# Causal sixteen-head attention between two gated, token-mixed feed-forward steps

A Trainium2 kernel in raw Bass, and a series of changes to it. Each change is traced through the code, then its result is given.

The kernel walks eight pairs of heads with `over_pairs`: the first and last pair are unrolled and the six between run two per trip of a `Fori`. For each pair `body` steps through 40 units of key block and query chunk: the tensor engine writes scores into banks 0 to 2, the scalar engine takes exponentials into `prob`, and `weighted` accumulates values in banks 3 and 4, while the vector and GPSIMD engines sum the weights into `part`. Pieces of a separate score product feed row maxima for later chunks, and `SIDE`, `DVE_SIDE` and `MAXIMA` give the units at which projections, row-maximum transposes, sums and output products run, mostly through bank 7, `misc`. The start lists run the first feed-forward, norms and projections, and the `END` and `LAST` lists the second feed-forward. All ordering between engines is by counting semaphores, whose targets for the pairs' work `Pair.count` derives from the pair number and an index.

## The inputs

The reference program's inputs, by name, type and shape:

~~~text
L0_attn_x_q: float32 [1, 2048, 128]
L0_attn_w_q: float32 [16, 64, 128]
L0_attn_w_k: float32 [16, 64, 128]
L0_attn_w_v: float32 [16, 64, 128]
L0_attn_w_o: float32 [1024, 128]
L0_ffn_W_r: float32 [128, 128]
L0_ffn_W_k: float32 [128, 128]
L0_ffn_W_v: float32 [128, 128]
L0_ffn_mu_r: float32 [128]
L0_ffn_mu_k: float32 [128]
~~~

## The kernel

This version passes the check below. Parts that the changes do not touch are left out, as marked.

~~~python
import numpy as np
import concourse.bass as bass
from concourse import mybir
from contextlib import ExitStack
C = 128
T = 2048
H = 16
D = 64
PAIRS = H // 2
CH = 512
NC = T // CH
TB = 128
BPC = CH // TB
NT = T // TB
EPS = 1e-5
SCALE = D ** -0.5
POOL_FROM = 320
UNITS = [(c, j, max(0, j - BPC * c) * TB) for c in range(NC) for j in range(BPC * (c + 1))]
NU = len(UNITS)
LAST = [UNITS.index((c, BPC * (c + 1) - 1, CH - TB)) for c in range(NC)]
PIECES = [(c, b, a, k) for c in range(NC) for b in range(BPC) for a in range(2) for k in range(c + 1)]
NM = len(PIECES)
LEAD = 42
NP = 4
ST_RING = 3
KH, KL, QH, QL = range(4)
PROJ, MROW, SUMS, OUTP, RECIP, NORM = "proj", "mrow", "sums", "outp", "recip", "norm"
SIDE = {1: (SUMS, -1, 3, 0), 4: (MROW, 0, 2, 0), 5: (PROJ, 1, 0, 0), 6: (PROJ, 1, 0, 1),
        8: (PROJ, 1, 0, 2), 9: (OUTP, -1, 3, 0), 10: (SUMS, 0, 0, 0), 11: (PROJ, 1, 1, 0),
        12: (PROJ, 1, 1, 1), 14: (PROJ, 1, 1, 2), 15: (PROJ, 1, 2, 0), 16: (PROJ, 1, 2, 1),
        17: (OUTP, 0, 0, 0), 18: (SUMS, 0, 1, 0), 20: (MROW, 0, 3, 0), 21: (PROJ, 1, 2, 2),
        24: (MROW, 1, 0, 0), 25: (OUTP, 0, 1, 0), 26: (SUMS, 0, 2, 0), 29: (PROJ, 1, 3, 0),
        30: (PROJ, 1, 3, 1), 32: (PROJ, 1, 3, 2), 33: (OUTP, 0, 2, 0), 34: (MROW, 1, 1, 0)}
DVE_SIDE = {3: (RECIP, -1, 3, 0), 7: (NORM, -1, 3, 0), 12: (RECIP, 0, 0, 0), 15: (NORM, 0, 0, 0),
            20: (RECIP, 0, 1, 0), 23: (NORM, 0, 1, 0), 28: (RECIP, 0, 2, 0), 31: (NORM, 0, 2, 0)}
MAXIMA = {3: (2, 0), 19: (3, 0), 23: (0, 1), 31: (1, 1)}
LEAD_0 = 24
SIDE_0 = {u: s for u, s in SIDE.items() if s[1] >= 0 and s[:3] != (MROW, 0, 2)}
SIDE_0.update({1: (PROJ, 0, 3, 0), 2: (PROJ, 0, 3, 1), 3: (PROJ, 0, 3, 2), 9: (MROW, 0, 2, 0)})
MAXIMA_0 = {8: (2, 0), 19: (3, 0), 23: (0, 1), 31: (1, 1)}
def slots_of(p, steps, first=None):
    if p.i is None and p.n == 0:
        return first or {u: s for u, s in steps.items() if s[1] >= 0}
    if p.i is None:
        return {u: s for u, s in steps.items() if s[1] < 1}
    return steps
def split_slot(p):
    return 4 if p.i is None and p.n == 0 else 2
def pieces_in(p, u):
    def before(u):
        return min(LEAD_0 + 3 * u, LEAD + 2 * u) if p.i is None and p.n == 0 else LEAD + 2 * u
    return [(p, g) if g < NM else (p.ahead(1), g - NM) for g in range(before(u), before(u + 1))
            if g < NM or p.i is not None or p.n == 0]
PE_START = [("mean", 0), ("mean", 1), ("mean", 2), ("mean", 3), ("var", 0), ("var", 1), ("spread", 0),
            ("var", 2), ("spread", 1), ("var", 3), ("spread", 2), ("spread", 3), ("mixed", 0),
            ("mixed", 1), ("value", 0), ("mixed", 2), ("value", 1), ("mean", 4), ("mixed", 3),
            ("value", 2), ("mean", 5), ("var", 4), ("value", 3), ("spread", 4), ("var", 5),
            ("mean", 6), ("spread", 5), ("proj", 0, 0), ("var", 6), ("mean", 7), ("proj", 0, 1),
            ("spread", 6), ("var", 7), ("spread", 7), ("proj", 0, 2), ("proj", 1, 0), ("proj", 1, 1),
            ("proj", 1, 2), ("proj", 2, 0), ("max", 0, 4), ("proj", 2, 1), ("max", 4, 8),
            ("proj", 2, 2), ("max", 8, 12), ("mrow", 0), ("max", 12, 24), ("mrow", 1)]
ACT_START = [("square", 0), ("square", 1), ("square", 2), ("square", 3), ("deviation", 0),
             ("deviation", 1), ("deviation", 2), ("previous", 0), ("deviation", 3), ("previous", 1),
             ("weights",), ("nonlinear", 0), ("previous", 2), ("nonlinear", 1), ("previous", 3),
             ("nonlinear", 2), ("square", 4), ("nonlinear", 3), ("deviation", 4), ("square", 5),
             ("high", 0), ("deviation", 5), ("square", 6), ("proj", 0, 0), ("deviation", 6),
             ("high", 1), ("square", 7), ("proj", 0, 1), ("deviation", 7), ("high", 2),
             ("high", 3), ("proj", 0, 2), ("proj", 1, 0), ("proj", 1, 1), ("proj", 1, 2),
             ("proj", 2, 0), ("proj", 2, 1), ("proj", 2, 2), ("mrow", 0), ("mrow", 1)]
DVE_START = [("center", 0), ("center", 1), ("center", 2), ("center", 3), ("inverse", 0),
             ("inverse", 1), ("scale", 0), ("inverse", 2), ("scale", 1), ("mix", 0), ("inverse", 3),
             ("scale", 2), ("mix", 1), ("scale", 3), ("weights",), ("mix", 2), ("update", 0),
             ("mix", 3), ("update", 1), ("center", 4), ("update", 2), ("center", 5), ("inverse", 4),
             ("update", 3), ("scale", 4), ("inverse", 5), ("center", 6), ("low", 0), ("scale", 5),
             ("inverse", 6), ("proj", 0, 0), ("center", 7), ("low", 1), ("proj", 0, 1), ("scale", 6),
             ("inverse", 7), ("scale", 7), ("low", 2), ("low", 3), ("proj", 1, 0),
             ("proj", 1, 1), ("proj", 2, 0), ("max", 0, 4), ("proj", 2, 1), ("max", 4, 8),
             ("neg", 0), ("max", 8, 24), ("neg", 1)]
HALF = CH // 2
PE_LAST = [("mean", 0), ("mean", 1), ("var", 0), ("var", 1), ("spread", 0), ("spread", 1),
           ("mixed", 0), ("mixed", 1), ("value", 0), ("value", 1)]
ACT_LAST = [("square", 0), ("square", 1), ("deviation", 0), ("deviation", 1), ("previous", 0),
            ("previous", 1), ("nonlinear", 0), ("nonlinear", 1)]
DVE_LAST = [("center", 0), ("center", 1), ("inverse", 0), ("inverse", 1), ("scale", 0), ("scale", 1),
            ("mix", 0), ("mix", 1), ("update", 0), ("update", 1)]
END_FIRST = {0: 20, 1: 27, 2: 34}
PE_END = {0: ("mean",), 1: ("var",), 2: ("spread",), 4: ("mixed",), 5: ("value",)}
ACT_END = {1: ("deviation",), 4: ("gate",)}
DVE_END = {0: ("center", "square"), 1: ("inverse",), 2: ("scale", "previous", "mix"),
           4: ("relu2",), 5: ("update",)}
def end_steps(steps, u):
    return [(name, c) for c, u0 in END_FIRST.items() for name in steps.get(u - u0, ())]
class Pair:
    def __init__(self, n, i=None, eng=None, bases=None):
        self.n, self.i, self.eng, self.bases = n, i, eng, bases
    def ahead(self, k):
        return Pair(self.n + k, self.i, self.eng, self.bases)
    def parity(self):
        return self.n % 2
    def count(self, sem, per_pair, index, each=1):
        fixed = (per_pair * self.n + index + 1) * each
        if self.i is None:
            return fixed
        if sem.name not in self.bases:
            self.bases[sem.name] = self.eng.snap(self.i * (2 * per_pair * each))
        return self.bases[sem.name] + fixed
def wait(eng, sem, pair, per_pair, index, each=1):
    n = pair.count(sem, per_pair, index, each)
    if not (isinstance(n, int) and n <= 0):
        eng.wait_ge(sem, n)
def over_pairs(nc, eng, body):
    body(Pair(0))
    with eng.Fori(0, (PAIRS - 2) // 2) as i:
        bases = {}
        body(Pair(1, i, eng, bases))
        body(Pair(2, i, eng, bases))
    body(Pair(PAIRS - 1))
def macaron_kernel(nc, x_t, w_qkv, w_o, w_r, w_k, w_v, mu_r, mu_k, out_t):
    f32, f32r, bf16 = mybir.dt.float32, mybir.dt.float32r, mybir.dt.bfloat16
    ALU, ACT, AX = mybir.AluOpType, mybir.ActivationFunctionType, mybir.AxisListType
    ctx = ExitStack()
    with ctx:
        def sb(name, shape, dt=f32):
            return ctx.enter_context(nc.sbuf_tensor(name, shape, dt))
        def sem(name):
            return ctx.enter_context(nc.semaphore(name))
# ... lines 127 to 167 left out
        def piece_of(flat, n):
            return flat[:, n * CH:(n + 1) * CH]
        def span(i):
            if i < 3 * NC - 1:
                return chunk(i % NC), slice(0, CH)
            h = i - (3 * NC - 1)
            return (slice((NC - 1) * CH + h * HALF, (NC - 1) * CH + (h + 1) * HALF),
                    slice(h * HALF, (h + 1) * HALF))
        def norm_of(i):
            return i if i < NC else i + NC
        def xc(i):
            return piece_of(pflat, i % NC) if i < 2 * NC else piece_of(hflat, 0)
        def sq(i):
            return piece_of(pflat, 4 + i % 2) if i < 2 * NC else piece_of(hflat, 1)
        def mixed(i, n):
            if i >= NC:
                return piece_of(hflat, 2 + n)
            return piece_of(pflat, 6 + n) if i % 2 == 0 else (lrow, yraw)[n][:, :]
        def gate_of(i):
            return piece_of(aflat, i % 2) if i < NC else piece_of(lflat, 0)
        def act_of(i):
            return piece_of(aflat, 2 + i % 2) if i < NC else piece_of(lflat, 1)
        def relu_of(i):
            return rb[:, :] if i < NC else piece_of(lflat, 3)
        def gated(i):
            return yn[:, :] if i < NC else piece_of(lflat, 2)
        ps = ctx.enter_context(nc.psum_tensor("ps", [128, 8, CH], f32))
        misc = ps[:, 7, :]
        def bank_of(kind, p, c, k):
            early = kind == PROJ and p.i is None and p.n == 0 and c < NC - 1
            return ps[:, 4, :] if early and (3 * c + k) % 2 else misc
        def max_bank(p, g):
            early = p.i is None and p.n == 0 and g < LEAD_0
            return ((5, 6, 0, 1)[g % 4], 4) if early else (5 + g % 2, 2)
        def norm_bank(i):
            return i % NC if i < 2 * NC else 5 if i < 3 * NC else 0
        def mix_bank(i, n):
            return 4 + n if i < NC else 6 - n if i < 2 * NC else 1 - n
        def value_bank(i):
            return 6 if i < 2 * NC else 1
# ... lines 208 to 227 left out
        def chunk(c):
            return slice(c * CH, (c + 1) * CH)
        def slot_of(u):
            return u % NP
        def st_bank(tile):
            return tile % ST_RING
        @block.sync
        def _(sp):
# ... lines 236 to 244 left out
            def operands(p, c):
                s, par = c % 2, p.parity()
                wait(sp, s_hv, p, 12, 3 * c + 1)
                wait(sp, s_lo, p, 8, 2 * c + 1)
                wait(sp, s_st, p.ahead(-2), 2 * NU, 2 * NU - 1)
                wait(sp, s_st, p.ahead(-1), 2 * NU, 2 * LAST[c] + 1)
                key, query = par * NC + c, 2 * NC + c
                both = slice(key, query + 1, query - key)
# ... lines 253 to 259 left out
            def row_max(p, c):
                wait(sp, s_mr, p, NC, c)
                sp.dma_start(terms2[64:65, 2 * NC + c, :, :].rearrange("o a t -> o (a t)")
                             .rearrange("o (r t) -> o r t", t=TB).bitcast(f32),
                             mrow[:, :].bitcast(f32)).then_inc(d_m, 16)
            def spread(p, c):
                wait(sp, s_lr, p, NC, c)
# ... lines 267 to 287 left out
            def body(p):
# ... lines 289 to 304 left out
                if more:
                    wait(sp, s_op, p.ahead(-1), NC, NC - 1)
                    sp.dma_start(wo[:, nxt.parity(), :],
                                 w_o.rearrange("(n r) c -> n r c", r=128)[bass.ds(first, 1), :, :]
# ... lines 309 to 328 left out
        def _(pe):
            def normal(step, i):
                xs, own = span(i)
                blocks = (own.stop - own.start) // TB
                if step == "mean":
# ... lines 334 to 337 left out
                    else:
                        pe.wait_ge(s_xa, NC * (PAIRS - 1) + i - 2 * NC + 1)
                        if i == 2 * NC:
                            pe.wait_ge(s_rd, NM * PAIRS)
                        else:
                            pe.wait_ge(f_x, min(i - NC, 2 * NC - 1))
# ... lines 344 to 379 left out
            def bank_free(bank):
                before = [t for t in tasks if bank_of(*t).offset == bank.offset]
                if before:
                    tasks.remove(before[0])
                    kind, p, c, k = before[0]
                    if kind == PROJ:
                        if k < 2:
                            wait(pe, s_lo, p, 8, 2 * c + k)
                        else:
                            wait(pe, s_hv, p, 12, 3 * c + 2)
                    else:
                        wait(pe, {MROW: s_mr, SUMS: s_lr, OUTP: s_xa}[kind], p, NC, c)
            def task(kind, p, c, k):
                bank = bank_of(kind, p, c, k)
                bank_free(bank)
                tasks.append((kind, p, c, k))
                if kind == PROJ:
                    if p.i is None and p.n == 0 and k == 0:
                        pe.wait_ge(l_hi, c + 1)
                        pe.wait_ge(l_lo, c + 1)
                    if c == 0 and k == 0:
                        wait(pe, s_wl, p, 1, 0)
                    if k < 2:
                        for n, (w, xx) in enumerate(((wh, xh), (wl, xh), (wh, xl))):
                            mm = pe.matmul(bank[:, :], w[:, k * 128:(k + 1) * 128], xx[:, chunk(c)],
                                           start=n == 0, stop=n == 2)
                    else:
                        for b in range(BPC):
                            t = BPC * c + b
                            for n, (w, xx) in enumerate(((wh, xh), (wl, xh), (wh, xl))):
                                mm = pe.matmul(bank[:, b * TB:(b + 1) * TB], xx[:, t * TB:(t + 1) * TB],
                                               w[:, 256:384], start=n == 0, stop=n == 2)
                    mm.then_inc(s_pj, 1)
                elif kind == MROW:
                    wait(pe, s_nm, p, NC, c)
                    pe.transpose(misc[0:8, 0:128], neg[:, c % 2, :], ident[:, :]).then_inc(s_mt, 1)
                elif kind == SUMS:
                    wait(pe, s_ac, p, NU, LAST[c])
                    wait(pe, s_pa, p, NU, LAST[c])
                    for a in range(2):
                        mm = pe.matmul(misc[D * a:D * a + D, :], ones[:, :], part[:, c % 2, a, :],
                                       start=True, stop=True)
                    mm.then_inc(s_sum, 1)
                else:
                    wait(pe, s_yn, p, NC, c)
                    wait(pe, d_wo, p, 1, 0, 16)
                    pe.matmul(misc[:, :], wo[:, p.parity(), :], yn[:, :], start=True, stop=True)\
                        .then_inc(s_op, 1)
            def piece(p, g):
                c, b, a, k = PIECES[g]
                number, back = max_bank(p, g)
                wait(pe, s_rd, p, NM, g - back)
                if (b, a, k) == (0, 0, 0):
                    wait(pe, d_a[c], p, 1, 0, 96)
                width = CH if k < c else (b + 1) * TB
                bank = ps[:, number, :]
                mm = pe.matmul(bank[:, 0:width], terms1[:, 2 * NC + c, a, b * TB:(b + 1) * TB],
                               terms1[:, p.parity() * NC + k, a, 0:width], start=True, stop=k < c)
                if k == c:
                    mm = pe.matmul(bank[:, width - TB:width], identb[:, :], above[:, :],
                                   start=False, stop=True)
                mm.then_inc(s_mx, 1)
            def scores(p, u, a):
                c, j, off = UNITS[u]
                n = 2 * u + a
                if j == 0 and a == 0:
                    wait(pe, d_m, p, NC, c, 16)
                wait(pe, s_ex, p, 2 * NU, n - ST_RING if n >= ST_RING else n - 2)
                bank = ps[:, st_bank(n), :]
                blk = slice(j % BPC * TB, (j % BPC + 1) * TB)
                pe.matmul(bank[:, off:CH], terms1[:, p.parity() * NC + j // BPC, a, blk],
                          terms1[:, 2 * NC + c, a, off:CH], start=True, stop=False)
                pe.matmul(bank[:, off:CH], terms2[:, p.parity() * NC + j // BPC, a, blk],
                          terms2[:, 2 * NC + c, a, off:CH], start=False, stop=True).then_inc(s_st, 1)
            def weighted(p, u):
                c, j, off = UNITS[u]
                if j == 0:
                    wait(pe, s_yr, p, NC, c - 2)
                    wait(pe, s_hv, p, 12, 3 * c + 2)
                wait(pe, s_ex, p, 2 * NU, 2 * u + 1)
                if j >= BPC * c:
                    wait(pe, s_mk, p, NT, BPC * c + j % BPC)
                for a in range(2):
                    mm = pe.matmul(ps[D * a:D * a + D, 3 + c % 2, off:CH],
                                   vals[:, p.parity() * NT + j, D * a:D * a + D],
                                   prob[:, slot_of(u), a, off:CH],
                                   start=j == 0, stop=u == LAST[c])
                mm.then_inc(s_pv, 1)
            zero = Pair(0)
            pe.wait_ge(s_set, 5)
            for what, *rest in PE_START:
                if what in ("mean", "var", "spread"):
                    normal(what, rest[0])
                elif what in ("mixed", "value"):
                    if rest[0] == 0 and what == "mixed":
                        pe.wait_ge(d_c, 48)
                    feed_forward(what, rest[0])
                elif what == "max":
                    if rest[0] == 0:
                        pe.wait_ge(f_x, NC)
                    for g in range(*rest):
                        piece(zero, g)
                elif what == "proj":
                    task(PROJ, zero, *rest)
                else:
                    task(MROW, zero, rest[0], 0)
            pe.wait_ge(s_set, 6)
            def end_step(step, c):
                if step in ("mixed", "value"):
                    feed_forward(step, NC + c)
                else:
                    normal(step, 2 * NC + c)
            def body(p):
                more = p.i is not None or p.n < PAIRS - 1
                side = slots_of(p, SIDE, SIDE_0)
                for u in range(NU):
                    pieces = pieces_in(p, u)
                    scores(p, u, 0)
                    for ahead, g in pieces[:1]:
                        piece(ahead, g)
                    scores(p, u, 1)
                    for ahead, g in pieces[1:]:
                        piece(ahead, g)
                    if u % 2 == 0:
                        for back in (2, 1):
                            if u:
                                weighted(p, u - back)
                            elif p.n > 0:
                                weighted(p.ahead(-1), NU - back)
                    if u in side:
                        kind, k, c, n = side[u]
                        task(kind, p.ahead(k), c, n)
                    if not more:
                        for step, c in end_steps(PE_END, u):
                            end_step(step, c)
                if more:
                    tasks.clear()
                    kind, k, c, n = SIDE[max(SIDE)]
                    tasks.append((kind, p.ahead(k), c, n))
            over_pairs(nc, pe, body)
            last = Pair(PAIRS - 1)
            weighted(last, NU - 2)
            weighted(last, NU - 1)
            task(SUMS, last, NC - 1, 0)
            for h in range(2):
                pe.wait_ge(s_yn, NC * PAIRS + h)
                own = slice(h * HALF, (h + 1) * HALF)
                pe.matmul(ps[:, 2 + h, own], wo[:, last.parity(), :], yn[:, own], start=True, stop=True)\
                    .then_inc(s_op, 1)
            for step, h in PE_LAST:
                end_step(step, NC - 1 + h)
        @block.scalar
        def _(act):
            def step(what, i):
                is_norm = what in ("square", "deviation")
                xs, own = span(i if is_norm else norm_of(i))
                if what == "square":
                    act.wait_ge(l_xc, i + 1)
                    if i >= 2:
                        act.wait_ge(l_var, i - 1 if i < 2 * NC else 3 * NC - 1)
                    act.activation(sq(i)[:, own], xc(i)[:, own], ACT.Square).then_inc(l_sq, 1)
                elif what == "deviation":
                    act.wait_ge(l_var, i + 1)
                    n = (own.stop - own.start) // TB
                    act.activation(rinv[:, BPC * i:BPC * i + n],
                                   ps[:, norm_bank(i), own.start:own.start + n], ACT.Sqrt,
                                   bias=eps[:, 0:1]).then_inc(l_std, 1)
                elif what == "high":
                    act.wait_ge(l_xn, NC + i + 1)
                    act.activation(xh[:, xs], xn[:, 1 + xs.start:1 + xs.stop], ACT.Copy)\
                        .then_inc(l_hi, 1)
                elif what == "previous":
                    act.wait_ge(s_omu, 1)
                    act.wait_ge(l_xn, norm_of(i) + 1)
                    if i >= 2:
                        act.wait_ge(f_z, 2 * (i - 1 if i < NC else 2 * NC - 1))
                    for n in range(2):
                        act.activation(mixed(i, n)[:, own], xn[:, xs], ACT.Copy,
                                       scale=omu[:, n:n + 1]).then_inc(f_t, 1)
                elif what == "gate":
                    act.wait_ge(f_z, 2 * i + 1)
                    if i >= 2:
# ... lines 562 to 575 left out
            def split_weights(p):
                wait(act, d_w, p, 1, 0, 16)
                wait(act, s_pj, p.ahead(-1), 12, 11)
                act.activation(wh[:, :], w_raw[:, :], ACT.Copy).then_inc(s_wh, 1)
            def task(kind, p, c, k):
                bank = bank_of(kind, p, c, k)
                if kind == PROJ:
                    wait(act, s_pj, p, 12, 3 * c + k)
                    if k < 2:
                        if k == 0:
                            if c >= 2:
                                wait(act, d_a[c - 2], p, 1, 0, 96)
                            else:
                                wait(act, d_a[c + 2], p.ahead(-1), 1, 0, 96)
                        act.activation(split[:, c % 2, (QH, KH)[k], :], bank[:, :], ACT.Copy).then_inc(s_hv, 1)
                    else:
                        wait(act, s_pv, p.ahead(-2), NU, NU - 1)
                        v0 = p.parity() * NT + BPC * c
                        act.activation(vals[:, v0:v0 + BPC, :].rearrange("p b c -> p (b c)"), bank[:, :],
                                       ACT.Copy).then_inc(s_hv, 1)
                elif kind == MROW:
                    wait(act, s_mt, p, NC, c)
                    wait(act, d_m, p, NC, c - 1, 16)
                    act.activation(mrow[:, :], misc[0:8, 0:128], ACT.Copy).then_inc(s_mr, 1)
                elif kind == SUMS:
                    wait(act, s_sum, p, NC, c)
                    wait(act, d_l, p, NC, c - 1, 32)
                    act.activation(lrow[:, :], misc[:, :], ACT.Copy).then_inc(s_lr, 1)
                    wait(act, s_pv, p, NU, LAST[c])
                    wait(act, s_yn, p, NC, c - 1)
                    act.activation(yraw[:, :], ps[:, 3 + c % 2, :], ACT.Copy).then_inc(s_yr, 1)
# ... lines 607 to 609 left out
            for what, *rest in ACT_START:
                if what == "weights":
                    split_weights(zero)
                elif what == "proj":
                    task(PROJ, zero, *rest)
                elif what == "mrow":
                    task(MROW, zero, rest[0], 0)
                else:
                    step(what, rest[0])
            def body(p):
                more = p.i is not None or p.n < PAIRS - 1
                side = slots_of(p, SIDE, SIDE_0)
                for u in range(NU):
                    c, j, off = UNITS[u]
                    wait(act, s_pv, p, NU, u - NP)
                    wait(act, s_ac, p, NU, u - NP)
                    wait(act, s_pa, p, NU, u - NP)
                    for a in range(2):
                        wait(act, s_st, p, 2 * NU, 2 * u + a)
                        act.activation(prob[:, slot_of(u), a, off:CH], ps[:, st_bank(2 * u + a), off:CH],
                                       ACT.Exp, scale=SCALE).then_inc(s_ex, 1)
                    if u in side:
                        kind, k, cc, n = side[u]
                        task(kind, p.ahead(k), cc, n)
                    if u == split_slot(p) and more:
                        split_weights(p.ahead(1))
                    if not more:
                        for what, c in end_steps(ACT_END, u):
                            step(what, (NC if what == "gate" else 2 * NC) + c)
            over_pairs(nc, act, body)
            act.activation(warm[:, 1:2], eps[:, :], ACT.Sqrt)
            for what, h in ACT_LAST:
                step(what, (3 * NC if what in ("square", "deviation") else 2 * NC) - 1 + h)
                if (what, h) == ("deviation", 1):
                    act.activation(warm[:, 2:3], eps[:, :], ACT.Tanh)
        @block.vector
        def _(dve):
            def step(what, i):
                norm = what in ("center", "square", "inverse", "scale", "low")
                xs, own = span(i if norm else norm_of(i))
                after_token = slice(1 + xs.start, 1 + xs.stop)
                if what == "center":
                    if i >= NC:
# ... lines 653 to 657 left out
                    dve.tensor_tensor(xc(i)[:, own], x[:, xs], ps[:, norm_bank(i), own], ALU.subtract)\
                        .then_inc(l_xc, 1)
                elif what == "square":
                    dve.wait_ge(l_xc, i + 1)
                    dve.tensor_tensor(sq(i), xc(i), xc(i), ALU.mult).then_inc(l_sq, 1)
                elif what == "inverse":
                    dve.wait_ge(l_std, i + 1)
                    n = (own.stop - own.start) // TB
                    dve.reciprocal(rinv[:, BPC * i:BPC * i + n], rinv[:, BPC * i:BPC * i + n])\
                        .then_inc(l_rs, 1)
                elif what == "scale":
                    dve.wait_ge(l_xc, i + 1)
                    dve.wait_ge(l_sp, i + 1)
                    if NC <= i < 2 * NC - 1:
                        dve.wait_ge(f_t, 2 * (i - NC) + 4)
                    dve.tensor_tensor(xn[:, after_token], xc(i)[:, own],
                                      ps[:, norm_bank(i), own], ALU.mult).then_inc(l_xn, 1)
                elif what == "low":
                    dve.wait_ge(l_hi, i + 1)
                    dve.tensor_tensor(xl[:, xs], xn[:, after_token], xh[:, xs].bitcast(f32), ALU.subtract).then_inc(l_lo, 1)
                elif what == "previous":
                    dve.wait_ge(l_xn, norm_of(i) + 1)
                    for n in range(2):
                        dve.tensor_scalar(mixed(i, n)[:, own], xn[:, xs], omu[:, n:n + 1],
                                          None, ALU.mult).then_inc(f_t, 1)
                elif what == "mix":
                    for n in range(2):
                        dve.wait_ge(f_t, 2 * i + n + 1)
                        dve.scalar_tensor_tensor(mixed(i, n)[:, own], xn[:, after_token],
                                                 mu[:, n:n + 1], mixed(i, n)[:, own], ALU.mult,
                                                 ALU.add)\
                            .then_inc(f_mix, 1)
                elif what == "relu2":
                    dve.wait_ge(f_z, 2 * i + 2)
                    dve.tensor_scalar(piece_of(lflat, 3), ps[:, mix_bank(i, 1), :], 0.0, None, ALU.max)\
# ... lines 693 to 707 left out
            def split_weights(p):
                wait(dve, s_wh, p, 1, 0)
                wait(dve, s_pj, p.ahead(-1), 12, 11)
                dve.tensor_tensor(wl[:, :], w_raw[:, :], wh[:, :].bitcast(f32), ALU.subtract)\
                    .then_inc(s_wl, 1)
            def task(kind, p, c, k):
                if kind == PROJ and k < 2:
                    wait(dve, s_hv, p, 12, 3 * c + k)
                    if k == 0:
                        if c >= 2:
                            wait(dve, d_a[c - 2], p, 1, 0, 96)
                        else:
                            wait(dve, d_a[c + 2], p.ahead(-1), 1, 0, 96)
                    dve.tensor_tensor(split[:, c % 2, (QL, KL)[k], :], bank_of(kind, p, c, k)[:, :],
                                      split[:, c % 2, (QH, KH)[k], :].bitcast(f32),
                                      ALU.subtract).then_inc(s_lo, 1)
                elif kind == RECIP:
                    wait(dve, d_l, p, NC, c, 32)
                    wait(dve, d_i, p, NC, c - 1, 16)
                    dve.reciprocal(icol[:, :], rcol[:, :]).then_inc(s_rc, 1)
                elif kind == NORM:
                    wait(dve, d_b, p, NC, c, 32)
                    wait(dve, s_yr, p, NC, c)
                    wait(dve, s_op, p, NC, c - 1)
                    dve.tensor_tensor(yn[:, :], yraw[:, :], rb[:, :], ALU.mult).then_inc(s_yn, 1)
                elif kind == OUTP:
                    wait(dve, s_op, p, NC, c)
                    wait(dve, s_xa, p, NC, c - NC)
                    dve.tensor_tensor(x[:, chunk(c)], x[:, chunk(c)], misc[:, :], ALU.add).then_inc(s_xa, 1)
            def piece(p, g):
                c, b, a, k = PIECES[g]
                width = CH if k < c else (b + 1) * TB
                wait(dve, s_mx, p, NM, g)
                dve.tensor_reduce(most[:, c % 2, 4 * a + b, k:k + 1], ps[:, max_bank(p, g)[0], 0:width], AX.X,
                                  ALU.max).then_inc(s_rd, 1)
            def maxima(p, c):
                wait(dve, s_rd, p, NM, max(g for g in range(NM) if PIECES[g][0] == c))
                wait(dve, s_mt, p, NC, c - 2)
                dve.tensor_reduce(neg[:, c % 2, :], most[:, c % 2, :, 0:c + 1], AX.X, ALU.max,
                                  negate=True).then_inc(s_nm, 1)
            def sums(p, u):
                c, j, off = UNITS[u]
                if j == 0 or u == LAST[c]:
                    return
                s, s0 = slot_of(u), slot_of(u - 1)
                wait(dve, s_ex, p, 2 * NU, 2 * u + 1)
                if j >= BPC * c:
                    wait(dve, s_mk, p, NT, BPC * c + j % BPC)
                if j == 1:
                    wait(dve, s_sum, p, NC, c - 2)
                    if off:
                        dve.tensor_copy(part[:, c % 2, :, 0:off], prob[:, s0, :, 0:off])
                    dve.tensor_tensor(part[:, c % 2, :, off:POOL_FROM], prob[:, s0, :, off:POOL_FROM],
                                      prob[:, s, :, off:POOL_FROM], ALU.add).then_inc(s_ac, 2)
                else:
                    wait(dve, s_ac, p, NU, u - 1)
                    dve.tensor_tensor(part[:, c % 2, :, off:POOL_FROM], part[:, c % 2, :, off:POOL_FROM],
                                      prob[:, s, :, off:POOL_FROM], ALU.add)\
                        .then_inc(s_ac, 2 if u == LAST[c] - 1 else 1)
# ... lines 767 to 770 left out
            for what, *rest in DVE_START:
                if what == "weights":
                    split_weights(zero)
                elif what == "max":
                    for g in range(*rest):
                        piece(zero, g)
                elif what == "neg":
                    maxima(zero, rest[0])
                elif what == "proj":
                    task(PROJ, zero, *rest)
                else:
                    step(what, rest[0])
                if (what, rest) == ("center", [NC - 1]):
                    dve.wait_ge(d_x, 32)
                    dve.tensor_scalar(omu[:, :], mu[:, :], -1.0, 1.0, ALU.mult, ALU.add)\
                        .then_inc(s_omu, 1)
            def end_step(what, c):
                norm = what in ("center", "square", "inverse", "scale")
                step(what, (2 * NC if norm else NC) + c)
            def side(p, u, more):
                for steps in (slots_of(p, SIDE, SIDE_0), slots_of(p, DVE_SIDE)):
                    if u in steps:
                        kind, k, c, n = steps[u]
                        task(kind, p.ahead(k), c, n)
                if u in slots_of(p, MAXIMA, MAXIMA_0):
                    c, k = slots_of(p, MAXIMA, MAXIMA_0)[u]
                    maxima(p.ahead(k), c)
                if u == split_slot(p) and more:
                    split_weights(p.ahead(1))
                if not more:
                    for what, c in end_steps(DVE_END, u):
                        end_step(what, c)
            def body(p):
                more = p.i is not None or p.n < PAIRS - 1
                for u in range(NU):
                    pieces = pieces_in(p, u)
                    for ahead, g in pieces[:1]:
                        piece(ahead, g)
                    if u:
                        side(p, u - 1, more)
                    for ahead, g in pieces[1:]:
                        piece(ahead, g)
                    if u and u % 2 == 0:
                        sums(p, u - 2)
                        sums(p, u - 1)
                sums(p, NU - 2)
                sums(p, NU - 1)
                side(p, NU - 1, more)
            over_pairs(nc, dve, body)
            last = Pair(PAIRS - 1)
            c = NC - 1
            halves = [slice(h * HALF, (h + 1) * HALF) for h in range(2)]
            wait(dve, s_sum, last, NC, c)
            wait(dve, s_pv, last, NU, NU - 1)
            wait(dve, s_op, last, NC, c - 1)
            for h, own in enumerate(halves):
                dve.reciprocal(rb[:, own], misc[:, own]).then_inc(s_rc, 1)
                wait(dve, s_rc, last, NC, c + h)
                dve.tensor_tensor(yn[:, own], ps[:, 3 + c % 2, own], rb[:, own], ALU.mult)\
                    .then_inc(s_yn, 1)
            for h, own in enumerate(halves):
                xs, _ = span(3 * NC - 1 + h)
                wait(dve, s_op, last, NC, c + h)
                dve.tensor_tensor(x[:, xs], x[:, xs], ps[:, 2 + h, own], ALU.add).then_inc(s_xa, 1)
            for what, h in DVE_LAST:
                end_step(what, c + h)
        @block.gpsimd
        def _(pool):
# ... lines 839 to 852 left out
            def body(p):
                for u in range(NU):
                    c, j, off = UNITS[u]
                    s, s0 = slot_of(u), slot_of(u - 1)
                    lo = max(off, POOL_FROM)
                    if j >= BPC * c:
                        wait(pool, s_ex, p, 2 * NU, 2 * u + 1)
                        pool.tensor_tensor(gate[:, u:u + 1], ones[:, 0:1], ones[:, 0:1], ALU.add)
                        diag = prob[:, s, :, off:off + TB]
# ... lines 862 to 864 left out
                    if j == 0:
                        continue
                    wait(pool, s_ex, p, 2 * NU, 2 * u + 1)
                    if j >= BPC * c:
                        wait(pool, s_mk, p, NT, BPC * c + j % BPC)
# ... lines 870 to 873 left out
                    else:
                        wait(pool, s_pa, p, NU, u - 1)
                        pool.tensor_tensor(part[:, c % 2, :, lo:CH], part[:, c % 2, :, lo:CH],
                                           prob[:, s, :, lo:CH], ALU.add).then_inc(s_pa, 1)
            over_pairs(nc, pool, body)
def kernel(**inputs):
# ... lines 880 to 882 left out
    def a(name):
        return np.asarray(inputs["L0_" + name])
    def pairs(w):
        return w.reshape(PAIRS, 2 * D, C).transpose(0, 2, 1)
# ... lines 887 to 895 left out
    args = [nc.dram_tensor(k, v.shape, _mybir.dt.from_np(v.dtype), kind="ExternalInput").ap()
            for k, v in arrays.items()]
    args.append(nc.dram_tensor("out_t", (C, T), _mybir.dt.float32, kind="ExternalOutput").ap())
# ... lines 899 to 903 left out
~~~

## The check

Each version is built for the chip and then run in the instruction-level simulator with its race detector on. The run must end, and the outputs must be finite and agree with the reference within bounds. A version can fail by a data race (a PSUM bank conflict among them), a semaphore race, a deadlock, NaN or inf, wrong values, a read of memory that it has not written, or a refusal by the build. The simulator fills memory that was never written with NaN and refuses most reads of bytes that still belong to an earlier tile.

## Change 1, to the kernel above

This one passes the check and is taken as given; later changes start from it.

~~~diff
--- before.py
+++ after.py
@@ -25,18 +25,19 @@
 ST_RING = 3
 KH, KL, QH, QL = range(4)
 PROJ, MROW, SUMS, OUTP, RECIP, NORM = "proj", "mrow", "sums", "outp", "recip", "norm"
-SIDE = {1: (SUMS, -1, 3, 0), 4: (MROW, 0, 2, 0), 5: (PROJ, 1, 0, 0), 6: (PROJ, 1, 0, 1),
+SIDE = {1: (SUMS, -1, 3, 0), 4: (MROW, 0, 2, 0), 5: (PROJ, 1, 0, 0), 7: (PROJ, 1, 0, 1),
         8: (PROJ, 1, 0, 2), 9: (OUTP, -1, 3, 0), 10: (SUMS, 0, 0, 0), 11: (PROJ, 1, 1, 0),
-        12: (PROJ, 1, 1, 1), 14: (PROJ, 1, 1, 2), 15: (PROJ, 1, 2, 0), 16: (PROJ, 1, 2, 1),
-        17: (OUTP, 0, 0, 0), 18: (SUMS, 0, 1, 0), 20: (MROW, 0, 3, 0), 21: (PROJ, 1, 2, 2),
-        24: (MROW, 1, 0, 0), 25: (OUTP, 0, 1, 0), 26: (SUMS, 0, 2, 0), 29: (PROJ, 1, 3, 0),
-        30: (PROJ, 1, 3, 1), 32: (PROJ, 1, 3, 2), 33: (OUTP, 0, 2, 0), 34: (MROW, 1, 1, 0)}
-DVE_SIDE = {3: (RECIP, -1, 3, 0), 7: (NORM, -1, 3, 0), 12: (RECIP, 0, 0, 0), 15: (NORM, 0, 0, 0),
-            20: (RECIP, 0, 1, 0), 23: (NORM, 0, 1, 0), 28: (RECIP, 0, 2, 0), 31: (NORM, 0, 2, 0)}
+        13: (PROJ, 1, 1, 1), 14: (PROJ, 1, 1, 2), 15: (OUTP, 0, 0, 0), 16: (SUMS, 0, 1, 0),
+        17: (PROJ, 1, 2, 0), 19: (PROJ, 1, 2, 1), 20: (MROW, 0, 3, 0), 21: (PROJ, 1, 2, 2),
+        22: (OUTP, 0, 1, 0), 24: (MROW, 1, 0, 0), 25: (SUMS, 0, 2, 0), 31: (OUTP, 0, 2, 0),
+        32: (MROW, 1, 1, 0), 33: (PROJ, 1, 3, 0), 35: (PROJ, 1, 3, 1), 36: (PROJ, 1, 3, 2)}
+DVE_SIDE = {3: (RECIP, -1, 3, 0), 7: (NORM, -1, 3, 0), 12: (RECIP, 0, 0, 0), 14: (NORM, 0, 0, 0),
+            18: (RECIP, 0, 1, 0), 21: (NORM, 0, 1, 0), 27: (RECIP, 0, 2, 0), 30: (NORM, 0, 2, 0)}
 MAXIMA = {3: (2, 0), 19: (3, 0), 23: (0, 1), 31: (1, 1)}
 LEAD_0 = 24
 SIDE_0 = {u: s for u, s in SIDE.items() if s[1] >= 0 and s[:3] != (MROW, 0, 2)}
-SIDE_0.update({1: (PROJ, 0, 3, 0), 2: (PROJ, 0, 3, 1), 3: (PROJ, 0, 3, 2), 9: (MROW, 0, 2, 0)})
+SIDE_0.update({0: (MROW, 0, 1, 0), 1: (PROJ, 0, 3, 0), 2: (PROJ, 0, 3, 1), 3: (PROJ, 0, 3, 2),
+               9: (MROW, 0, 2, 0)})
 MAXIMA_0 = {8: (2, 0), 19: (3, 0), 23: (0, 1), 31: (1, 1)}
 def slots_of(p, steps, first=None):
     if p.i is None and p.n == 0:
@@ -44,8 +45,6 @@
     if p.i is None:
         return {u: s for u, s in steps.items() if s[1] < 1}
     return steps
-def split_slot(p):
-    return 4 if p.i is None and p.n == 0 else 2
 def pieces_in(p, u):
     def before(u):
         return min(LEAD_0 + 3 * u, LEAD + 2 * u) if p.i is None and p.n == 0 else LEAD + 2 * u
@@ -58,7 +57,7 @@
             ("mean", 6), ("spread", 5), ("proj", 0, 0), ("var", 6), ("mean", 7), ("proj", 0, 1),
             ("spread", 6), ("var", 7), ("spread", 7), ("proj", 0, 2), ("proj", 1, 0), ("proj", 1, 1),
             ("proj", 1, 2), ("proj", 2, 0), ("max", 0, 4), ("proj", 2, 1), ("max", 4, 8),
-            ("proj", 2, 2), ("max", 8, 12), ("mrow", 0), ("max", 12, 24), ("mrow", 1)]
+            ("proj", 2, 2), ("max", 8, 12), ("mrow", 0), ("max", 12, 24)]
 ACT_START = [("square", 0), ("square", 1), ("square", 2), ("square", 3), ("deviation", 0),
              ("deviation", 1), ("deviation", 2), ("previous", 0), ("deviation", 3), ("previous", 1),
              ("weights",), ("nonlinear", 0), ("previous", 2), ("nonlinear", 1), ("previous", 3),
@@ -66,7 +65,7 @@
              ("high", 0), ("deviation", 5), ("square", 6), ("proj", 0, 0), ("deviation", 6),
              ("high", 1), ("square", 7), ("proj", 0, 1), ("deviation", 7), ("high", 2),
              ("high", 3), ("proj", 0, 2), ("proj", 1, 0), ("proj", 1, 1), ("proj", 1, 2),
-             ("proj", 2, 0), ("proj", 2, 1), ("proj", 2, 2), ("mrow", 0), ("mrow", 1)]
+             ("proj", 2, 0), ("proj", 2, 1), ("proj", 2, 2), ("mrow", 0)]
 DVE_START = [("center", 0), ("center", 1), ("center", 2), ("center", 3), ("inverse", 0),
              ("inverse", 1), ("scale", 0), ("inverse", 2), ("scale", 1), ("mix", 0), ("inverse", 3),
              ("scale", 2), ("mix", 1), ("scale", 3), ("weights",), ("mix", 2), ("update", 0),
@@ -83,7 +82,7 @@
             ("previous", 1), ("nonlinear", 0), ("nonlinear", 1)]
 DVE_LAST = [("center", 0), ("center", 1), ("inverse", 0), ("inverse", 1), ("scale", 0), ("scale", 1),
             ("mix", 0), ("mix", 1), ("update", 0), ("update", 1)]
-END_FIRST = {0: 20, 1: 27, 2: 34}
+END_FIRST = {0: 19, 1: 25, 2: 32}
 PE_END = {0: ("mean",), 1: ("var",), 2: ("spread",), 4: ("mixed",), 5: ("value",)}
 ACT_END = {1: ("deviation",), 4: ("gate",)}
 DVE_END = {0: ("center", "square"), 1: ("inverse",), 2: ("scale", "previous", "mix"),
@@ -442,6 +441,8 @@
             def scores(p, u, a):
                 c, j, off = UNITS[u]
                 n = 2 * u + a
+                if p.i is None and p.n == 0 and n < ST_RING:
+                    wait(pe, s_rd, p, NM, LEAD_0 - 1)
                 if j == 0 and a == 0:
                     wait(pe, d_m, p, NC, c, 16)
                 wait(pe, s_ex, p, 2 * NU, n - ST_RING if n >= ST_RING else n - 2)
@@ -631,7 +632,7 @@
                     if u in side:
                         kind, k, cc, n = side[u]
                         task(kind, p.ahead(k), cc, n)
-                    if u == split_slot(p) and more:
+                    if u == 4 and more:
                         split_weights(p.ahead(1))
                     if not more:
                         for what, c in end_steps(ACT_END, u):
@@ -795,7 +796,7 @@
                 if u in slots_of(p, MAXIMA, MAXIMA_0):
                     c, k = slots_of(p, MAXIMA, MAXIMA_0)[u]
                     maxima(p.ahead(k), c)
-                if u == split_slot(p) and more:
+                if u == 4 and more:
                     split_weights(p.ahead(1))
                 if not more:
                     for what, c in end_steps(DVE_END, u):
@@ -808,12 +809,9 @@
                         piece(ahead, g)
                     if u:
                         side(p, u - 1, more)
+                        sums(p, u - 1)
                     for ahead, g in pieces[1:]:
                         piece(ahead, g)
-                    if u and u % 2 == 0:
-                        sums(p, u - 2)
-                        sums(p, u - 1)
-                sums(p, NU - 2)
                 sums(p, NU - 1)
                 side(p, NU - 1, more)
             over_pairs(nc, dve, body)
~~~

## Change 2, on top of change 1

~~~diff
--- before.py
+++ after.py
@@ -25,19 +25,18 @@
 ST_RING = 3
 KH, KL, QH, QL = range(4)
 PROJ, MROW, SUMS, OUTP, RECIP, NORM = "proj", "mrow", "sums", "outp", "recip", "norm"
-SIDE = {1: (SUMS, -1, 3, 0), 4: (MROW, 0, 2, 0), 5: (PROJ, 1, 0, 0), 7: (PROJ, 1, 0, 1),
+SIDE = {1: (SUMS, -1, 3, 0), 4: (MROW, 0, 2, 0), 6: (PROJ, 1, 0, 0), 7: (PROJ, 1, 0, 1),
         8: (PROJ, 1, 0, 2), 9: (OUTP, -1, 3, 0), 10: (SUMS, 0, 0, 0), 11: (PROJ, 1, 1, 0),
-        13: (PROJ, 1, 1, 1), 14: (PROJ, 1, 1, 2), 15: (OUTP, 0, 0, 0), 16: (SUMS, 0, 1, 0),
-        17: (PROJ, 1, 2, 0), 19: (PROJ, 1, 2, 1), 20: (MROW, 0, 3, 0), 21: (PROJ, 1, 2, 2),
-        22: (OUTP, 0, 1, 0), 24: (MROW, 1, 0, 0), 25: (SUMS, 0, 2, 0), 31: (OUTP, 0, 2, 0),
-        32: (MROW, 1, 1, 0), 33: (PROJ, 1, 3, 0), 35: (PROJ, 1, 3, 1), 36: (PROJ, 1, 3, 2)}
+        13: (PROJ, 1, 1, 1), 14: (PROJ, 1, 1, 2), 16: (OUTP, 0, 0, 0), 17: (SUMS, 0, 1, 0),
+        18: (PROJ, 1, 2, 0), 19: (PROJ, 1, 2, 1), 20: (MROW, 0, 3, 0), 21: (PROJ, 1, 2, 2),
+        23: (OUTP, 0, 1, 0), 24: (MROW, 1, 0, 0), 25: (SUMS, 0, 2, 0), 32: (OUTP, 0, 2, 0),
+        33: (MROW, 1, 1, 0), 34: (PROJ, 1, 3, 0), 35: (PROJ, 1, 3, 1), 37: (PROJ, 1, 3, 2)}
 DVE_SIDE = {3: (RECIP, -1, 3, 0), 7: (NORM, -1, 3, 0), 12: (RECIP, 0, 0, 0), 14: (NORM, 0, 0, 0),
-            18: (RECIP, 0, 1, 0), 21: (NORM, 0, 1, 0), 27: (RECIP, 0, 2, 0), 30: (NORM, 0, 2, 0)}
+            19: (RECIP, 0, 1, 0), 21: (NORM, 0, 1, 0), 27: (RECIP, 0, 2, 0), 30: (NORM, 0, 2, 0)}
 MAXIMA = {3: (2, 0), 19: (3, 0), 23: (0, 1), 31: (1, 1)}
 LEAD_0 = 24
 SIDE_0 = {u: s for u, s in SIDE.items() if s[1] >= 0 and s[:3] != (MROW, 0, 2)}
-SIDE_0.update({0: (MROW, 0, 1, 0), 1: (PROJ, 0, 3, 0), 2: (PROJ, 0, 3, 1), 3: (PROJ, 0, 3, 2),
-               9: (MROW, 0, 2, 0)})
+SIDE_0.update({0: (PROJ, 0, 3, 0), 1: (PROJ, 0, 3, 1), 2: (PROJ, 0, 3, 2), 9: (MROW, 0, 2, 0)})
 MAXIMA_0 = {8: (2, 0), 19: (3, 0), 23: (0, 1), 31: (1, 1)}
 def slots_of(p, steps, first=None):
     if p.i is None and p.n == 0:
@@ -57,7 +56,7 @@
             ("mean", 6), ("spread", 5), ("proj", 0, 0), ("var", 6), ("mean", 7), ("proj", 0, 1),
             ("spread", 6), ("var", 7), ("spread", 7), ("proj", 0, 2), ("proj", 1, 0), ("proj", 1, 1),
             ("proj", 1, 2), ("proj", 2, 0), ("max", 0, 4), ("proj", 2, 1), ("max", 4, 8),
-            ("proj", 2, 2), ("max", 8, 12), ("mrow", 0), ("max", 12, 24)]
+            ("proj", 2, 2), ("max", 8, 12), ("mrow", 0), ("max", 12, 24), ("mrow", 1)]
 ACT_START = [("square", 0), ("square", 1), ("square", 2), ("square", 3), ("deviation", 0),
              ("deviation", 1), ("deviation", 2), ("previous", 0), ("deviation", 3), ("previous", 1),
              ("weights",), ("nonlinear", 0), ("previous", 2), ("nonlinear", 1), ("previous", 3),
@@ -65,7 +64,7 @@
              ("high", 0), ("deviation", 5), ("square", 6), ("proj", 0, 0), ("deviation", 6),
              ("high", 1), ("square", 7), ("proj", 0, 1), ("deviation", 7), ("high", 2),
              ("high", 3), ("proj", 0, 2), ("proj", 1, 0), ("proj", 1, 1), ("proj", 1, 2),
-             ("proj", 2, 0), ("proj", 2, 1), ("proj", 2, 2), ("mrow", 0)]
+             ("proj", 2, 0), ("proj", 2, 1), ("proj", 2, 2), ("mrow", 0), ("mrow", 1)]
 DVE_START = [("center", 0), ("center", 1), ("center", 2), ("center", 3), ("inverse", 0),
              ("inverse", 1), ("scale", 0), ("inverse", 2), ("scale", 1), ("mix", 0), ("inverse", 3),
              ("scale", 2), ("mix", 1), ("scale", 3), ("weights",), ("mix", 2), ("update", 0),
@@ -441,8 +440,6 @@
             def scores(p, u, a):
                 c, j, off = UNITS[u]
                 n = 2 * u + a
-                if p.i is None and p.n == 0 and n < ST_RING:
-                    wait(pe, s_rd, p, NM, LEAD_0 - 1)
                 if j == 0 and a == 0:
                     wait(pe, d_m, p, NC, c, 16)
                 wait(pe, s_ex, p, 2 * NU, n - ST_RING if n >= ST_RING else n - 2)
@@ -809,9 +806,12 @@
                         piece(ahead, g)
                     if u:
                         side(p, u - 1, more)
-                        sums(p, u - 1)
                     for ahead, g in pieces[1:]:
                         piece(ahead, g)
+                    if u and u % 2 == 0:
+                        sums(p, u - 2)
+                        sums(p, u - 1)
+                sums(p, NU - 2)
                 sums(p, NU - 1)
                 side(p, NU - 1, more)
             over_pairs(nc, dve, body)
~~~

The change shifts several `SIDE` slots and one `DVE_SIDE` slot, returns `("mrow", 1)` to the start lists, drops the `s_rd` wait from `scores`, and pairs the `sums` calls. Two things are to be checked: whether the first `scores` writes remain ordered after early `piece` reads of banks 0 and 1, and whether `OUTP` at slot 32 can complete for the `mean` step at `END_FIRST[2]`.

`PE_START` ends with `("max", 12, 24), ("mrow", 1)`. That `MROW` waits for `s_nm` at 2, which `maxima(zero, 1)` gives after waiting for `s_rd` at 24. Pieces 22 and 23 are the last early users of banks 0 and 1, so all early reads lie behind that count. The first `scores` follow the transpose on the tensor engine, where the Trainium skill's TensorE page has matmuls start in program order. The writes are therefore ordered. Both start lists hold `("mrow", 1)` and `SIDE_0` does not, so one copy answers one transpose.

In the last pair's iteration 32, `task` stands before `end_steps`: the `OUTP` matmul is issued, fed by `NORM` at 30, and then `mean` waits for `s_xa` at 28 + 2 + 1 = 31. The vector engine reaches `side(p, 32)` in iteration 33. Before it stand `sums` of units 30 and 31, which need exponentials of scores already issued. Inside `side`, `OUTP` precedes `center`, so the addition raises `s_xa` to 31 and `mean` proceeds. Paired `sums` reach unit 22 at iteration 24, before `SUMS` at 25.

Verdict: it passes the check.

Result: the version passed the check.

## Change 3, on top of change 1

~~~diff
--- before.py
+++ after.py
@@ -34,10 +34,9 @@
 DVE_SIDE = {3: (RECIP, -1, 3, 0), 7: (NORM, -1, 3, 0), 12: (RECIP, 0, 0, 0), 14: (NORM, 0, 0, 0),
             18: (RECIP, 0, 1, 0), 21: (NORM, 0, 1, 0), 27: (RECIP, 0, 2, 0), 30: (NORM, 0, 2, 0)}
 MAXIMA = {3: (2, 0), 19: (3, 0), 23: (0, 1), 31: (1, 1)}
-LEAD_0 = 24
+LEAD_0 = 28
 SIDE_0 = {u: s for u, s in SIDE.items() if s[1] >= 0 and s[:3] != (MROW, 0, 2)}
-SIDE_0.update({0: (MROW, 0, 1, 0), 1: (PROJ, 0, 3, 0), 2: (PROJ, 0, 3, 1), 3: (PROJ, 0, 3, 2),
-               9: (MROW, 0, 2, 0)})
+SIDE_0.update({0: (PROJ, 0, 3, 0), 1: (PROJ, 0, 3, 1), 2: (PROJ, 0, 3, 2), 9: (MROW, 0, 2, 0)})
 MAXIMA_0 = {8: (2, 0), 19: (3, 0), 23: (0, 1), 31: (1, 1)}
 def slots_of(p, steps, first=None):
     if p.i is None and p.n == 0:
@@ -57,7 +56,7 @@
             ("mean", 6), ("spread", 5), ("proj", 0, 0), ("var", 6), ("mean", 7), ("proj", 0, 1),
             ("spread", 6), ("var", 7), ("spread", 7), ("proj", 0, 2), ("proj", 1, 0), ("proj", 1, 1),
             ("proj", 1, 2), ("proj", 2, 0), ("max", 0, 4), ("proj", 2, 1), ("max", 4, 8),
-            ("proj", 2, 2), ("max", 8, 12), ("mrow", 0), ("max", 12, 24)]
+            ("proj", 2, 2), ("max", 8, 12), ("mrow", 0), ("max", 12, 28), ("mrow", 1)]
 ACT_START = [("square", 0), ("square", 1), ("square", 2), ("square", 3), ("deviation", 0),
              ("deviation", 1), ("deviation", 2), ("previous", 0), ("deviation", 3), ("previous", 1),
              ("weights",), ("nonlinear", 0), ("previous", 2), ("nonlinear", 1), ("previous", 3),
@@ -65,7 +64,7 @@
              ("high", 0), ("deviation", 5), ("square", 6), ("proj", 0, 0), ("deviation", 6),
              ("high", 1), ("square", 7), ("proj", 0, 1), ("deviation", 7), ("high", 2),
              ("high", 3), ("proj", 0, 2), ("proj", 1, 0), ("proj", 1, 1), ("proj", 1, 2),
-             ("proj", 2, 0), ("proj", 2, 1), ("proj", 2, 2), ("mrow", 0)]
+             ("proj", 2, 0), ("proj", 2, 1), ("proj", 2, 2), ("mrow", 0), ("mrow", 1)]
 DVE_START = [("center", 0), ("center", 1), ("center", 2), ("center", 3), ("inverse", 0),
              ("inverse", 1), ("scale", 0), ("inverse", 2), ("scale", 1), ("mix", 0), ("inverse", 3),
              ("scale", 2), ("mix", 1), ("scale", 3), ("weights",), ("mix", 2), ("update", 0),
@@ -74,7 +73,7 @@
              ("inverse", 6), ("proj", 0, 0), ("center", 7), ("low", 1), ("proj", 0, 1), ("scale", 6),
              ("inverse", 7), ("scale", 7), ("low", 2), ("low", 3), ("proj", 1, 0),
              ("proj", 1, 1), ("proj", 2, 0), ("max", 0, 4), ("proj", 2, 1), ("max", 4, 8),
-             ("neg", 0), ("max", 8, 24), ("neg", 1)]
+             ("neg", 0), ("max", 8, 24), ("neg", 1), ("max", 24, 28)]
 HALF = CH // 2
 PE_LAST = [("mean", 0), ("mean", 1), ("var", 0), ("var", 1), ("spread", 0), ("spread", 1),
            ("mixed", 0), ("mixed", 1), ("value", 0), ("value", 1)]
@@ -441,8 +440,6 @@
             def scores(p, u, a):
                 c, j, off = UNITS[u]
                 n = 2 * u + a
-                if p.i is None and p.n == 0 and n < ST_RING:
-                    wait(pe, s_rd, p, NM, LEAD_0 - 1)
                 if j == 0 and a == 0:
                     wait(pe, d_m, p, NC, c, 16)
                 wait(pe, s_ex, p, 2 * NU, n - ST_RING if n >= ST_RING else n - 2)
@@ -499,14 +496,12 @@
                     for ahead, g in pieces[:1]:
                         piece(ahead, g)
                     scores(p, u, 1)
+                    if u:
+                        weighted(p, u - 1)
+                    elif p.n > 0:
+                        weighted(p.ahead(-1), NU - 1)
                     for ahead, g in pieces[1:]:
                         piece(ahead, g)
-                    if u % 2 == 0:
-                        for back in (2, 1):
-                            if u:
-                                weighted(p, u - back)
-                            elif p.n > 0:
-                                weighted(p.ahead(-1), NU - back)
                     if u in side:
                         kind, k, c, n = side[u]
                         task(kind, p.ahead(k), c, n)
@@ -519,7 +514,6 @@
                     tasks.append((kind, p.ahead(k), c, n))
             over_pairs(nc, pe, body)
             last = Pair(PAIRS - 1)
-            weighted(last, NU - 2)
             weighted(last, NU - 1)
             task(SUMS, last, NC - 1, 0)
             for h in range(2):
~~~

The change raises `LEAD_0` to 28, extends the start lists accordingly, restores `("mrow", 1)` there, removes the `s_rd` wait from `scores`, and issues `weighted` every iteration. Two things are to be checked: whether every early `piece` read of banks 0 and 1 is ordered before the first `scores` writes there, and whether `weighted` runs exactly once per unit, the tail after `over_pairs` included.

`LEAD_0` is 28, so pieces 24 to 27 also take `(5, 6, 0, 1)[g % 4]`: piece 26 lies in bank 0 and piece 27 in bank 1. `DVE_START` runs `("neg", 1)` before `("max", 24, 28)`. The tensor engine's `("mrow", 1)` waits for `s_nm` at 2, and `maxima(zero, 1)` stands on `s_rd` at 24 only. The read of piece 26 is the 27th count. Score n = 0 then waits for `d_m` at 16, which belongs to chunk 0, and its `s_ex` target is not positive.

So score 0 writes bank 0 while the vector engine may still be reducing piece 26 from it. The first wait for `s_rd` at 27 belongs to piece 28, issued after that score. Score 1 on bank 1 lacks the 28th count in the same way, but bank 0 is written first. Per the Trainium skill's PSUM page, colliding reads mostly return wrong data, and here the maximum may take in scores.

`weighted` itself is balanced: `body` covers units 0 to 38, the next pair's unit 0 or the tail covers 39, giving 40 per pair.

Verdict: it fails with a data race.

Result: the version failed with a data race.

~~~text
PsumBankConflict: PSUM bank conflict (core 0): DVE READ(ps) and the earlier PE WRITE(ps) both use PSUM bank 0, partitions 0-31, and nothing orders them: the earlier instruction is PE instruction #187 and engine DVE is only synchronized with PE instructions through #183. Two engines may not access one 2048-byte PSUM bank within the same 32-partition quadrant at the same time, reads included and whether or not their bytes overlap (here partitions 0-127 on PE and 0-127 on DVE): the bank is one single-ported RAM per partition and the hardware does not arbitrate. On trn2 the NEFF runs to completion and NRT reports TRAINIUM_NC_ERROR_TYPE_PSUM_COLLISION (NRT_EXEC_COMPLETED_WITH_ERR, code 1004), a colliding read can return corrupted data and a colliding Activation or DVE write is mostly dropped; measured for every pairing of a PE write, an Activation read or write and a DVE read or write in one block, clean across quadrants and across banks. Order the two with a semaphore wait, or put them on different banks. (neuron-cc's scheduler fences such pairs, in a pass concourse does not run; Tile serializes the accesses to each PSUM bank.)
[cut]
~~~

## Change 4, on top of change 1

~~~diff
--- before.py
+++ after.py
@@ -65,7 +65,7 @@
              ("high", 0), ("deviation", 5), ("square", 6), ("proj", 0, 0), ("deviation", 6),
              ("high", 1), ("square", 7), ("proj", 0, 1), ("deviation", 7), ("high", 2),
              ("high", 3), ("proj", 0, 2), ("proj", 1, 0), ("proj", 1, 1), ("proj", 1, 2),
-             ("proj", 2, 0), ("proj", 2, 1), ("proj", 2, 2), ("mrow", 0)]
+             ("proj", 2, 0), ("proj", 2, 1), ("proj", 2, 2), ("mrow", 0), ("mrow", 1)]
 DVE_START = [("center", 0), ("center", 1), ("center", 2), ("center", 3), ("inverse", 0),
              ("inverse", 1), ("scale", 0), ("inverse", 2), ("scale", 1), ("mix", 0), ("inverse", 3),
              ("scale", 2), ("mix", 1), ("scale", 3), ("weights",), ("mix", 2), ("update", 0),
@@ -809,9 +809,12 @@
                         piece(ahead, g)
                     if u:
                         side(p, u - 1, more)
-                        sums(p, u - 1)
                     for ahead, g in pieces[1:]:
                         piece(ahead, g)
+                    if u and u % 2 == 0:
+                        sums(p, u - 2)
+                        sums(p, u - 1)
+                sums(p, NU - 2)
                 sums(p, NU - 1)
                 side(p, NU - 1, more)
             over_pairs(nc, dve, body)
~~~

The change appends `("mrow", 1)` to `ACT_START` and returns the vector engine's `sums` calls to pairs on even iterations. Two things are to be checked: whether each scalar-engine copy into `mrow` answers one transpose into `misc`, with `s_mr` matching `s_mt`, and whether the paired `sums` calls raise `s_ac` in time for the scalar engine's and `SUMS` waits.

`ACT_START` now ends with `("mrow", 1)` and `SIDE_0` keeps `0: (MROW, 0, 1, 0)`, so the scalar engine copies chunk 1 into `mrow` twice. `PE_START` has only `("mrow", 0)`, so chunk 1 is transposed once, at slot 0. The first copy waits for `s_mt` at 2; scores 0 and 1 need no `s_ex`, so the tensor engine reaches slot 0 and gives that count. The copy raises `s_mr` to 2.

After unit 0's exponentials the slot-0 copy again waits for `s_mt` at 2 and `d_m` at 16, both already met before the first copy ran. The scores awaited between them were issued ahead of the transpose. No semaphore orders the second write of `mrow` behind the first, and the race is met there. The harm goes further: `s_mr` at 2 also lets `row_max` for chunk 1 read `mrow`, and lets slot 1's projection overwrite `misc`, beside the second copy.

The paired `sums` calls are sound: unit u - 4 is counted by iteration u - 2, and unit 22 at iteration 24, before `SUMS` at 25.

Verdict: it fails with a data race.

Result: the version failed with a data race.

~~~text
RaceCondition: Single-core race (core 0)
WRITE(mrow) without proper synchronization with prior op WRITE(mrow) which is Activation instruction #53, but this WRITE is only synchronized with Activation instructions through #52.
Prior Instruction I-6277 : ACT Activation wait:S[d_m]>=16 out=[dt.float32r@mrow_set:[[128, 8], [1, 128]]] in=[dt.float32@ps_set+3584:[[4096, 8], [1, 128]], 0, 1, 0] func=ActivationFunctionType.Copy  update:S[s_mr]++1
Current Instruction I-6284 : ACT Activation wait:S[d_m]>=16 out=[dt.float32r@mrow_set:[[128, 8], [1, 128]]] in=[dt.float32@ps_set+3584:[[4096, 8], [1, 128]], 0, 1, 0] func=ActivationFunctionType.Copy  update:S[s_mr]++1
~~~
